# A change to a kernel

A Trainium2 kernel in raw Bass. Each change is traced through the code before it is run; then its result is given, and at the end why.

## The inputs

From the reference program:

~~~python
kernel_name = 'mk_adaln_d1_jaxref_r8_900f2b'
~~~

The reference program's inputs, by name, type and shape:

~~~text
L0_attn_x: float32 [8, 512, 128]
L0_attn_W_in: float32 [384, 128]
L0_attn_W_zxbcdt: float32 [772, 128]
L0_attn_conv_w: float32 [512, 4]
L0_attn_conv_b: float32 [512]
L0_attn_dt_bias: float32 [4]
L0_attn_A_log: float32 [4]
L0_attn_D_param: float32 [4]
L0_attn_norm_pre_w: float32 [128]
L0_attn_norm_gated_w: float32 [256]
L0_attn_W_out: float32 [128, 256]
L0_ffn_w_router: float32 [128, 8]
L0_ffn_w1: float32 [8, 128, 512]
L0_ffn_b1: float32 [8, 512]
L0_ffn_w2: float32 [8, 512, 128]
L0_ffn_b2: float32 [8, 128]
L0_c: float32 [8, 128]
L0_wmod: float32 [128, 768]
~~~

## The kernel

This version passes the check below. Parts that the changes do not touch are left out, as marked.

~~~python
import numpy as np
import concourse.bass as bass
from concourse import mybir
from contextlib import ExitStack
P = 128
F32 = mybir.dt.float32
ALU = mybir.AluOpType
ACT = mybir.ActivationFunctionType
AX = mybir.AxisListType.X
EPS = 1e-5
BIG = 1.0e30
WHOLE = 12582912.0
TOPK = 2
I32, U32 = mybir.dt.int32, mybir.dt.uint32
def wait(eng, sem, value):
    if isinstance(value, int) and value <= 0:
        return
    eng.wait_ge(sem, value)
def slots(eng, n, lag, body):
    for s in range(lag):
        body(s)
    with eng.Fori(lag, n) as s:
        body(s)
    for s in range(n, n + lag):
        body(s)
def few_slots(n, ahead, lag, body):
    for s in range(-ahead, n + lag):
        body(s, s % 2)
def inside(i, n):
    return not isinstance(i, int) or 0 <= i < n
def build(nc, x, W_in, W_z, conv_w, conv_b, dt_bias, A_log, D_param, norm_pre_w, norm_gated_w, W_out,
          w_router, w1, b1, w2, b2, c_in, wmod, consts, out):
    NB, T, D = x.shape
    NC = T // P
    NT = NB * NC
    NX = norm_gated_w.shape[0] // P
    DI = NX * P
    NH = A_log.shape[0]
    HD = DI // NH
    NBLK = NX + 2
    KC = conv_w.shape[1]
    NE, _, HID = w1.shape
    NK = HID // P
    XB0, DT0 = DI, DI + NBLK * P
    assert D == P and T == 512
    NTOK = NB * T
    RING = 8
    TILES = TOPK * NT + NE - 1
    C = layout(NB, NC, NE, TILES)
    h2_d = nc.dram_tensor("second_layernorm_rows", [NTOK, P], F32, kind="Internal").ap()
    res_d = nc.dram_tensor("expert_results", [TOPK * NTOK + TILES * P, P], F32, kind="Internal").ap()
    acs_d = nc.dram_tensor("summed_decay_rows", [NT * NH, P], F32, kind="Internal").ap()
    mod_d = nc.dram_tensor("modulation_rows", [2, NB, P], F32, kind="Internal").ap()
    with ExitStack() as ctx:
        def sb(name, shape, dt=F32):
            return ctx.enter_context(nc.sbuf_tensor(name, shape, dt))
        def pb(name, shape, dt=F32):
            return ctx.enter_context(nc.psum_tensor(name, shape, dt))
        def sem(name):
            return ctx.enter_context(nc.semaphore(name))
        x_sb = sb("x_sb", [P, NB, NC, P])
        hold = sb("hold", [P, 2 * NB * T])
        qT = hold[:, 0:NB * T].rearrange("p (b t) -> p b t", b=NB)
        hT = hold[:, NB * T:2 * NB * T].rearrange("p (b t) -> p b t", b=NB)
        res = hold[:, 0:2 * NB * T].rearrange("p (b k c d) -> p b k c d", k=TOPK, c=NC, d=P)
        w1_sb = sb("w1_sb", [P, NE, HID])
# ... lines 67 to 73 left out
        NR = NE * NK + NBLK + NX + 1 + NB
# ... lines 75 to 115 left out
        t1, t2, sq, rb = (big[:, i, :] for i in range(4, 8))
        hq = sb("hq", [P, 2, 2, T])
        xbcT = sb("xbcT", [P, 2, NBLK, T])
        wz_nat = xbcT[:, 0, 0:2, :].rearrange("p k (a d) -> p (k a) d", d=P)[:, 0:NX + NBLK, :]
        wmod_sb = xbcT[:, 1, 0:2, :].rearrange("p k t -> p (k t)")[:, 0:6 * P]
        acc = [big[:, j, :] for j in range(4)]
        cth = [sb("cth_a", [P, T])[:, :], sb("cth_b", [P, T])[:, :]]
        acsB = [big[:, 4, :], big[:, 5, :]]
        E4 = [big[:, 6, :], big[:, 7, :]]
        M4 = [sb("M4a", [P, NH * P]), sb("M4b", [P, NH * P])]
        xB = sb("xB", [P, NC, DI + P])
        Gm = sb("Gm", [P, P])
        xdt = sb("xdt", [P, 2, DI])
        xdec = sb("xdec", [P, 2, DI])
        xD = sb("xD", [P, 2, DI])
        zth = sb("zth", [P, 2, DI])
        zs = sb("zs", [P, 2, DI])
        yo = sb("yo", [P, DI])
        yd = sb("yd", [P, DI])
        ys = sb("ys", [P, DI])
        yz = sb("yz", [P, 2, DI])
        junk = sb("junk", [P, DI])
        ynT = sb("ynT", [P, 2, DI])
        gbd = hq[:, 0, :, :].rearrange("p a (b d) -> p (a b) d", d=P)
        wout_nat = zs[:, 0, :]
        dtT = zth[0:NB * NH, :, :].rearrange("p i d -> p (i d)")
        dts = xB[:, 0:2, :].rearrange("p c d -> p (c d)").rearrange("p (i n) -> p i n", i=6)
        state = sb("state", [P, 2, DI])
# ... lines 144 to 148 left out
        h2T = M4
        shB, scB = (xbcT[:, 0, 2 * i:2 * i + 2, :].rearrange("p k (a d) -> p (k a) d", d=P) for i in range(2))
        NP = 2 * NC
        NA = NT * NE
        def routed(i):
            return hold[:, i * NA:(i + 1) * NA].rearrange("p (a e) -> p a e", e=NE)
# ... lines 155 to 173 left out
        E_ = cth[0][:, 0:TILES]
        tb, tsel = (cth[1][:, i * TILES:(i + 1) * TILES] for i in range(2))
        tbT = cth[1][0:TILES, 2 * TILES:2 * TILES + P]
        t_exp = sb("t_exp", [1, TILES], I32)
        src_ix = sb("src_ix", [P, TILES], U32)
# ... lines 179 to 182 left out
        gT = big[:, 6:8, :]
        xtT = yz[:, 0, :].rearrange("p (i d) -> p i d", i=2)
        b1c = sb("b1c", [P, 4, NK])
        b2c = M4[0][:, :].rearrange("p (i d) -> p i d", i=4)
        yt = M4[1][:, :].rearrange("p (i d) -> p i d", i=4)
        bank = [pb(f"bank{i}", [P, 512]) for i in range(8)]
# ... lines 189 to 191 left out
        s_one, s_pre, s_prd, s_pra = sem("memsets_done"), sem("prep_pe"), sem("prep_dve"), sem("prep_act")
        s_gd, s_gm, s_ge = sem("gate_diag"), sem("gate_mm"), sem("gate_evac")
        s_ag = sem("stats_combined")
        s_st, s_stc, s_rs, s_rl2 = sem("stats_part"), sem("stats_done"), sem("rstd_ready"), sem("rstf_step")
        a_xh, a_T, a_ev, a_q, a_qr = sem("a_normalised"), sem("a_transposed"), sem("a_modulated"), sem("a_q"), sem("a_q_rot")
        a_t1, a_t2, a_rp, a_sq, a_n = sem("a_t1"), sem("a_t2"), sem("a_roped"), sem("a_squared"), sem("a_meansq")
        a_ln, a_ex, a_h = sem("a_ln"), sem("a_rms"), sem("a_h")
        a_d, a_de, a_dT, a_dc = sem("a_dt"), sem("a_dt_evac"), sem("a_dt_T"), sem("a_dt_done")
        s_da, s_dv, s_dp = sem("dt_act"), sem("dt_dve"), sem("dt_pe")
        s_hq = [sem("hq_even"), sem("hq_odd")]
        b_cv, b_acc, b_tap, b_tp, b_cth, b_cs = (sem("b_conv_proj"), sem("b_conv_first"), sem("b_conv_tap"),
                                                 sem("b_conv_sum"), sem("b_conv_tanh"), sem("b_conv_out"))
        b_T, b_Te, b_E, b_z, b_th, b_zs = (sem("b_T"), sem("b_T_evac"), sem("b_E"),
                                                      sem("b_z"), sem("b_z_tanh"), sem("b_zs"))
        b_St = sem("b_St")
        b_GS, b_Gm, b_M, b_xdt, b_xdec, b_xD = (sem("b_GS"), sem("b_Gm"), sem("b_M"), sem("b_xdt"), sem("b_xdec"), sem("b_xD"))
        b_sd, b_S, b_Y, b_yo, b_yd, b_ys, b_yz, b_ss = (sem("b_sdec"), sem("b_state"), sem("b_Y"), sem("b_yo"), sem("b_yd"),
                                                        sem("b_ysum"), sem("b_yz"), sem("b_ss"))
        b_rg, b_yT, b_yTe, b_O, b_xo, b_x2 = (sem("b_rg"), sem("b_yT"), sem("b_yT_evac"), sem("b_out"), sem("b_xo"),
                                             sem("b_x2"))
        s_acs, s_acT, s_acE, s_acD = sem("decay_sums"), sem("decay_sums_turned"), sem("decay_rows"), sem("decay_rows_stored")
# ... lines 213 to 235 left out
        LAG_Y, LAG_T, LAG_O = 2, 3, 4
        CONV0, CONV1, CONV_T, CONV2 = -7, -6, -5, -4
        def at(b, par, c, lag):
            db, cc = (c - lag) // NC, (c - lag) % NC
            b2 = b + db
            if not inside(b2, NB):
                return None
            return NC * b2 + cc, b2, (par + db) % 2, cc
        EARLY = NBLK
        def late(i):
            return None if i is None or (isinstance(i[0], int) and i[0] < EARLY) else i
        def run_b(slot, drain):
            def batch(b, par):
                for c in range(NC):
                    slot(b, par, c)
# ... lines 251 to 260 left out
        def phase_b(eng, slot, drain):
            for batch in run_b(slot, drain):
                with eng.Fori(1, NB // 2 - 1) as j:
                    batch(2 * j, 0)
                    batch(2 * j + 1, 1)
        def tiles(eng, stage):
            for u in range(-RING, RING):
                stage(u, u % RING)
            rounds = TILES // RING - 1
            with eng.Fori(1, rounds) as j:
                for u in range(RING):
                    stage(RING * j + u, u)
            for t in range(RING * rounds, TILES + RING):
                stage(t, t % RING)
        def tile(t, u, lag):
            return (t - lag, (u - lag) % RING) if inside(t - lag, TILES) else None
        def nth(t, u, ring):
            return t // ring if isinstance(t, int) else (t - u) * (RING // ring) // RING + u // ring
        def by_head(ap):
            return ap.rearrange("p (h q) -> p h q", h=NH)
        def per_head(ap, n):
            return ap.unsqueeze(2).broadcast_to([P, NH, n])
        def tokens(ap, b):
            return ap[:, bass.ds(b, 1), :].rearrange("p b t -> p (b t)")
        def chunk(ap, k):
            return ap[:, :, :, :].rearrange("p b c d -> p (b c) d")[:, bass.ds(k, 1), :].rearrange("p a d -> p (a d)")
        @block.sync
        def _(sp):
            for dst, src in ((cst[:, 0:3 * P], consts[:, 0:3 * P]), (rows[R_B1:R_CB, :], b1.rearrange("e (k p) -> (e k) p", p=P)),
                             (rows[R_CB:R_NG, :], conv_b.rearrange("(k p) -> k p", p=P)),
                             (rows[R_NG:R_NP, :], norm_gated_w.rearrange("(k p) -> k p", p=P)),
                             (rows[R_NP:R_C, :], norm_pre_w.rearrange("(k p) -> k p", p=P)),
                             (rows[R_C:NR, :], c_in)):
                sp.dma_start(dst, src).then_inc(s_cst, 16)
            for b in range(NB):
                sp.dma_start(x_sb[:, b, :, :], x[b, :, :].rearrange("(c p) d -> p c d", p=P)).then_inc(s_x[b], 16)
            sp.dma_start(cst[:, 3 * P:], consts[:, 3 * P:]).then_inc(s_cst2, 16)
            sp.wait_ge(s_x[NB - 1], 16)
            sp.dma_start(w1_sb[:, :, :], w1.rearrange("e d h -> d e h")).then_inc(s_moe, 16)
            sp.dma_start(w2_sb[:, :, :, :], w2.rearrange("e (k p) d -> p e k d", p=P)).then_inc(s_moe, 16)
            sp.dma_start(b2B[:, :, :], b2.rearrange("(a e) d -> a e d", a=1).broadcast_to([P, NE, P])).then_inc(s_moe, 16)
            sp.wait_ge(s_one, 1)
            sp.dma_start(wrz[:, NB * NE:(NB + 1) * NE], w_router).then_inc(s_moe, 16)
            sp.wait_ge(a_h, NB)
            sp.wait_ge(s_ge, NB)
            def fetch(b, par):
                wait(sp, b_z, NC * (b - 1))
                wait(sp, b_O, NC * (b - 1))
                for i, src in enumerate((hT, qT)):
                    sp.dma_start(hq[:, par, i, :], tokens(src, b)).then_inc(s_hq[par], 16)
            def spread(k, par):
                wait(sp, b_gap, k - 1)
                sp.dma_start(acsB[par], acs_d[bass.ds(NH * k, NH), :].rearrange("(a h) l -> a (h l)", a=1).broadcast_to([P, NH * P])
                             ).then_inc(b_row[par], 16)
            def batch_rows(b):
                for c in range(2, NC + 2):
                    spread(NC * b + c, c % 2)
            for par in range(2):
                fetch(par, par)
            sp.wait_ge(s_acE, 1)
            sp.dma_start(acs_d, acsT[:, :]).then_inc(s_acD, 16)
            sp.wait_ge(s_acD, 16)
            for par in range(2):
                spread(par, par)
            batch_rows(0)
            batch_rows(1)
            with sp.Fori(1, NB // 2 - 1) as j:
                for par in range(2):
                    fetch(2 * j + par, par)
                    batch_rows(2 * j + par)
            fetch(NB - 2, 0)
            batch_rows(NB - 2)
            fetch(NB - 1, 1)
            for c in range(2, NC):
                spread(NC * (NB - 1) + c, c % 2)
            sp.wait_ge(s_md, 16)
            sp.wait_ge(b_Y, NC * (NB - 1))
            for i, dst in enumerate((shB, scB)):
                sp.dma_start(dst, mod_d[i:i + 1, :, :].broadcast_to([P, NB, P])).then_inc(s_mb, 16)
            for g in range(NB // 2):
                sp.wait_ge(c_xm, 2 * g + 2)
                sp.dma_start(h2_d[g * NP * P:(g + 1) * NP * P, :].rearrange("(b p c) d -> p b (c d)", b=2, c=NC),
                             xm[g % 2].rearrange("p (b n) -> p b n", b=2)).then_inc(c_h2[g], 16)
# ... lines 344 to 355 left out
        def _(act):
            act.preload_act_table_set("natural_log_exp_and_others")
            for dst, src in ((win[:, :], W_in[0:P, :]),
                             (wmod_sb[:, :], wmod), (small[:, 0:NH], dt_bias.rearrange("(a h) -> a h", a=1)),
                             (small[:, NH:2 * NH], A_log.rearrange("(a h) -> a h", a=1)),
# ... lines 361 to 363 left out
                             (cw[:, :, :], conv_w.rearrange("(k p) t -> p k t", p=P))):
                act.dma_start(dst, src).then_inc(s_wts, 16)
            act.wait_ge(s_prd, 1)
            nc.scalar.activation(siluc[:, 0, :], cols[:, R_C:NR], ACT.Exp, scale=-1.0).then_inc(s_pra, 1)
# ... lines 368 to 376 left out
            def conv_first(n, j):
                act.wait_ge(b_cv, n + 1)
                wait(act, b_cs, n - 3)
                nc.scalar.activation(acc[j], bank[j % 2][:, :], ACT.Identity, scale=cwh[:, j, KC - 1:KC],
                                     bias=cbh[:, j:j + 1]).then_inc(b_acc, 1)
            def gates(b):
                act.wait_ge(s_gm, b + 1)
                o = bank[g_bank[b % 2]]
                for k in range(NX):
                    nc.scalar.activation(woB[:, b, k, :], o[:, k * P:(k + 1) * P], ACT.Copy,
                                         scale=cols[:, R_NG + k:R_NG + k + 1])
                nc.scalar.activation(gbB[:, b, :], o[:, NX * P:(NX + 1) * P], ACT.Copy).then_inc(s_ge, 1)
            def phase_a(s, par):
                if inside(s - 2, NB):
                    act.wait_ge(a_rp, s - 1)
                    wait(act, a_n, s - 2)
                    nc.scalar.activation(sq, tokens(qT, s - 2), ACT.Square).then_inc(a_sq, 1)
                if inside(s - 3, NB):
                    act.wait_ge(a_n, s - 2)
# ... lines 396 to 419 left out
            def slot(b, par, c):
                if i := at(b, par, c, LAG_Y):
                    k, _, _, cc = i
                    act.wait_ge(b_Y, k + 1)
                    wait(act, b_ys, k)
                    for h in range(NH):
                        head = slice(h * HD, (h + 1) * HD)
                        if cc:
                            ins = nc.scalar.activation(yo[:, head], bank[7][:, DI + h * HD:DI + (h + 1) * HD], ACT.Copy,
                                                       scale=dec[:, 1, bass.ds(NH * k + h, 1)])
                        elif h == 0:
                            ins = nc.scalar.activation(yo[:, :], xB[:, 0, 0:DI], ACT.Copy, scale=0.0)
                    ins.then_inc(b_yo, 1)
                if i := at(b, par, c, 0):
                    k, _, _, cc = i
                    act.wait_ge(b_T, k + 1)
                    wait(act, b_xD, k - 3)
                    wait(act, b_St, k - 3)
                    nc.scalar.activation(xB[:, cc, :], bank[2][:, 0:DI + P], ACT.Copy).then_inc(b_Te, 1)
                if i := at(b, par, c, LAG_T):
                    k, _, _, cc = i
                    act.wait_ge(b_yT, k + 1)
                    wait(act, b_O, k - 1)
                    nc.scalar.activation(ynT[:, cc % 2, :], bank[6][:, 0:DI], ACT.Copy).then_inc(b_yTe, 1)
                    wait(act, b_ms, k - 1)
                    nc.scalar.activation(junk[:, :], yz[:, cc % 2, :], ACT.Square, scale=float(DI) ** -0.5,
                                         accum_out=ss[:, cc % 2, :]).then_inc(b_ss, 1)
                if i := at(b, par, c, 0):
                    k, kb, _, cc = i
                    act.wait_ge(b_row[cc % 2], 16 * (2 * kb + cc // 2 + 1))
                    wait(act, b_M, k - 1)
                    for h in range(NH):
                        ins = nc.scalar.activation(E4[cc % 2][:, h * P:(h + 1) * P], acsB[cc % 2][:, h * P:(h + 1) * P], ACT.Abs,
                                                   bias=nacs[:, bass.ds(NH * k + h, 1)])
                    ins.then_inc(b_gap, 1)
                    act.wait_ge(b_z, k + 1)
                    wait(act, b_zs, k - 1)
                    nc.scalar.activation(zth[:, cc % 2, :], bank[4][:, 0:DI], ACT.Tanh).then_inc(b_th, 1)
                    act.wait_ge(b_gap, k + 1)
                    nc.scalar.activation(E4[cc % 2], E4[cc % 2], ACT.Exp, scale=-1.0).then_inc(b_E, 1)
                if i := at(b, par, c, CONV_T):
                    n, _, _, j = i
                    act.wait_ge(b_tp, n + 1)
                    wait(act, b_cs, n - 1)
                    nc.scalar.activation(cth[j % 2], acc[j], ACT.Tanh).then_inc(b_cth, 1)
                if i := late(at(b, par, c, CONV0)):
                    conv_first(i[0], i[3])
            act.wait_ge(s_dv, 4)
            def second_rstd(n, part):
                act.wait_ge(s_stc, n)
                nc.scalar.activation(lnv[:, part], mv[:, 1, part], ACT.Ln, bias=eps[:, 0:1]).then_inc(s_rl2, 1)
                act.wait_ge(s_rl2, n)
                nc.scalar.activation(rstd[:, part], lnv[:, part], ACT.Exp, scale=-0.5).then_inc(s_rs, 1)
            def columns(g):
                for i in range(2):
                    act.wait_ge(c_T, 2 * g + i + 1)
                    wait(act, c_lg, 2 * g + i - 1)
                    nc.scalar.activation(h2T[i][:, :], bank[i][:, :], ACT.Copy).then_inc(c_ev, 1)
            def drain(i):
                if i == 0:
                    act.preload_act_table_set("natural_log_exp_and_others")
                if i == 1:
                    second_rstd(2, slice(0, NT - NP))
# ... lines 483 to 507 left out
            for b in range(NB):
# ... lines 509 to 512 left out
                ins.then_inc(f_w, 1)
        @block.gpsimd
        def _(pool):
            nc.gpsimd.memset(ones[:, :], 1.0)
            nc.gpsimd.memset(nhalf[:, :], -0.5)
            nc.gpsimd.memset(wdtz[:, :], 0.0)
            nc.gpsimd.memset(wrz[:, 0:NB * NE], 0.0)
            nc.gpsimd.memset(wrz[:, (NB + 1) * NE:], 0.0)
            for e in range(NE):
                nc.gpsimd.memset(desc[:, e:e + 1], float(NE - e))
            nc.gpsimd.memset(eps[:, :], EPS).then_inc(s_one, 1)
            pool.wait_ge(s_prd, 13)
            for dst, g in ((gad, 2), (gbd, 5)):
                ins = nc.gpsimd.tensor_tensor(dst[:, :, :], ident.unsqueeze(1).broadcast_to([P, NB, P]),
                                              mod[:, g, :].unsqueeze(2).broadcast_to([P, NB, P]), ALU.mult)
            ins.then_inc(s_gd, 1)
            def phase_a(s, par):
                if inside(s - 3, NB):
                    pool.wait_ge(a_ex, s - 2)
                    nc.gpsimd.tensor_tensor(tokens(hT, s - 3), tokens(qT, s - 3), rb, ALU.mult).then_inc(a_h, 1)
                if inside(s - 1, NB):
                    pool.wait_ge(a_t2, s)
                    nc.gpsimd.tensor_tensor(tokens(qT, s - 1), t1, t2, ALU.add).then_inc(a_rp, 1)
            few_slots(NB, 1, 4, phase_a)
            pool.wait_ge(s_dv, 6)
            pool.wait_ge(s_prd, 3)
            def slot(b, par, c):
                if i := at(b, par, c, LAG_Y):
                    k, kb, _, cc = i
                    if cc in (1, 2):
                        pool.wait_ge(b_S, (NC - 1) * kb + cc)
                        nc.gpsimd.tensor_tensor(by_head(sdec[:, :]), by_head(state[:, (cc + 1) % 2, :]),
                                                per_head(dec[:, 2, bass.ds(NH * k, NH)], HD), ALU.mult).then_inc(b_sd, 1)
                if i := at(b, par, c, 1):
                    k, kb, _, cc = i
                    xv = by_head(xB[:, cc, 0:DI])
                    pool.wait_ge(b_Te, k + 1)
                    wait(pool, b_Y, k - 1)
                    nc.gpsimd.tensor_tensor(by_head(xdt[:, cc % 2, :]), xv,
                                            per_head(dt_[:, bass.ds(k, 1), :].rearrange("p a h -> p (a h)"), HD),
                                            ALU.mult).then_inc(b_xdt, 1)
                    if cc != NC - 1:
                        wait(pool, b_St, k - 1)
                        nc.gpsimd.tensor_tensor(by_head(xdec[:, cc % 2, :]), xv,
                                                per_head(dtdec[:, bass.ds(k, 1), :].rearrange("p a h -> p (a h)"), HD),
                                                ALU.mult).then_inc(b_xdec, 1)
                    wait(pool, b_yd, k - 1)
                    nc.gpsimd.tensor_tensor(by_head(xD[:, cc % 2, :]), xv, per_head(hb[:, 2 * NH:3 * NH], HD), ALU.mult
                                            ).then_inc(b_xD, 1)
                if i := at(b, par, c, 1):
                    k, _, _, cc = i
                    q = cc % 2
                    pool.wait_ge(b_E, k + 1)
                    pool.wait_ge(b_Gm, k + 1)
                    wait(pool, b_Y, k - 1)
                    nc.gpsimd.tensor_tensor(by_head(M4[q][:, :]), by_head(E4[q]),
                                            Gm[:, :].unsqueeze(1).broadcast_to([P, NH, P]), ALU.mult).then_inc(b_M, 1)
                if i := at(b, par, c, LAG_T):
                    k, _, _, cc = i
                    q = cc % 2
                    pool.wait_ge(b_ss, k + 1)
                    wait(pool, b_rg, k - 1)
                    nc.gpsimd.tensor_tensor(ms[:, q, :], ss[:, q, :], eps[:, :], ALU.add).then_inc(b_ms, 1)
                    pool.wait_ge(b_ms, k + 1)
                    wait(pool, b_xo, k - 1)
                    nc.gpsimd.tensor_tensor(rg[:, q, :], ms[:, q, :], nhalf[:, :], ALU.pow).then_inc(b_rg, 1)
                if i := at(b, par, c, LAG_Y):
                    k, _, _, cc = i
                    pool.wait_ge(b_yd, k + 1)
                    wait(pool, b_yz, k)
                    nc.gpsimd.tensor_tensor(ys[:, :], yo[:, :], yd[:, :], ALU.add).then_inc(b_ys, 1)
            def scale(g):
                for i in range(2):
                    pool.wait_ge(c_xh, 2 * g + i + 1)
                    x3 = xh2[g % 2][:, i * T:(i + 1) * T].rearrange("p (c d) -> p c d", d=P)
                    nc.gpsimd.tensor_tensor(x3, x3, scB[:, 2 * g + i:2 * g + i + 1, :].broadcast_to([P, NC, P]), ALU.mult
                                            ).then_inc(c_sx, 1)
            def drain(i):
                if i == 2:
                    pool.wait_ge(s_mb, 32)
                if i in (2, 3):
                    scale(i - 2)
            phase_b(pool, slot, drain)
            scale(NB // 2 - 2)
            scale(NB // 2 - 1)
            pool.wait_ge(s_cst2, 16)
            for g in range(TOPK * NT // 8):
                half = slice(8 * (g % 2), 8 * (g % 2) + 8)
                pool.wait_ge(t_tile, g + 1)
                nc.gpsimd.tensor_tensor(istile[:, half, :], istile[:, half, :],
                                        cst[:, C["ids"]][:, 8 * g:8 * g + 8].unsqueeze(2).broadcast_to([P, 8, TILES]), ALU.mult
                                        ).then_inc(t_num, 1)
            for g in range(NB // 2):
                pool.wait_ge(c_h2[g], 16)
            pool.wait_ge(t_src, 1)
            AHEAD = 4
            for t in range(TILES + AHEAD):
                if t < TILES:
                    wait(pool, e_T, t - RING + 1)
                    nc.gpsimd.indirect_dma_start(xt[:, t % RING, :], None, h2_d,
                                                 bass.IndirectOffsetOnAxis(src_ix[:, t:t + 1], 0)).then_inc(e_ld[t % RING], 16)
                if t >= AHEAD:
                    n = t - AHEAD
                    pool.wait_ge(e_y, n + 1)
                    nc.gpsimd.indirect_dma_start(res_d, bass.IndirectOffsetOnAxis(dst_ix[:, n:n + 1], 0), yt[:, n % 4, :], None
                                                 ).then_inc(e_sc[n % 4], 16)
            for b in range(NB):
                pool.wait_ge(f_sum, b + 1)
                nc.gpsimd.tensor_tensor(res[:, b, 1, :, :], res[:, b, 0, :, :], gbB[:, b:b + 1, :].broadcast_to([P, NC, P]),
                                        ALU.mult).then_inc(f_gb, 1)
        @block.vector
        def _(dve):
            X_FIRST = NB // 2 + 1
            dve.wait_ge(s_pre, 1)
            nc.vector.tensor_copy(cols[:, :], bank[0][:, 0:NR]).then_inc(s_prd, 1)
            def stats(b):
                for c in range(NC):
                    ins = nc.vector.bn_stats(st6[:, bass.ds(NC * b + c, 1), :].rearrange("p a m -> p (a m)"),
                                             x_sb[:, bass.ds(b, 1), c, :].rearrange("p b d -> p (b d)"))
                ins.then_inc(s_st, 1)
# ... lines 633 to 700 left out
            def normalise(b, xh):
                for c in range(NC):
                    ins = nc.vector.tensor_scalar(xh[:, c * P:(c + 1) * P],
                                                  x_sb[:, bass.ds(b, 1), c, :].rearrange("p b d -> p (b d)"),
                                                  mv[:, 0, bass.ds(NC * b + c, 1)],
                                                  rstd[:, bass.ds(NC * b + c, 1)], ALU.subtract, ALU.mult)
                return ins
            dve.wait_ge(s_rs, 1)
            def conv_taps(n, j):
                dve.wait_ge(b_acc, n + 1)
                for t in range(1, KC):
                    ins = nc.vector.scalar_tensor_tensor(out=acc[j][:, t:T], in0=bank[j % 2][:, 0:T - t],
                                                         scalar=cwh[:, j, KC - 1 - t:KC - t], in1=acc[j][:, t:T],
                                                         op0=ALU.mult, op1=ALU.add)
                    if t < KC - 1:
                        ins.then_inc(b_tap, 1)
                        dve.wait_ge(b_tap, (KC - 2) * n + t)
                ins.then_inc(b_tp, 1)
            dve.wait_ge(s_cst2, 16)
            def phase_a(s, par):
                if inside(s + 1, NB):
                    wait(dve, a_T, s)
                    normalise(s + 1, xh[:, 1 - par, :]).then_inc(a_xh, 1)
                if inside(s - 1, NB):
                    dve.wait_ge(a_q, s)
                    wait(dve, a_rp, s - 1)
                    nc.vector.tensor_tensor(t1, bank[1][:, :], ropeC, ALU.mult).then_inc(a_t1, 1)
                    dve.wait_ge(a_qr, s)
                    nc.vector.tensor_tensor(t2, bank[2][:, :], ropeS, ALU.mult).then_inc(a_t2, 1)
                if inside(s - NB - 1, EARLY):
                    conv_taps(s - NB - 1, s - NB - 1)
# ... lines 732 to 745 left out
            def link(ins):
                chain[0] += 1
                ins.then_inc(s_link, 1)
                dve.wait_ge(s_link, chain[0])
# ... lines 750 to 770 left out
            dve.wait_ge(s_dv, 6)
            def tap(i, t):
                n, _, _, j = i
                if t == 1:
                    dve.wait_ge(b_acc, n + 1)
                else:
                    dve.wait_ge(b_tap, (KC - 2) * n + t - 1)
                nc.vector.scalar_tensor_tensor(out=acc[j][:, t:T], in0=bank[j % 2][:, 0:T - t],
                                               scalar=cwh[:, j, KC - 1 - t:KC - t], in1=acc[j][:, t:T],
                                               op0=ALU.mult, op1=ALU.add).then_inc(b_tap if t < KC - 1 else b_tp, 1)
            def slot(b, par, c):
                conv = late(at(b, par, c, CONV1))
                if i := at(b, par, c, CONV2):
                    n, bw, wpar, j = i
                    dve.wait_ge(b_cth, n + 1)
                    wait(dve, b_T if j < NX else b_GS, NC * (bw - 1))
                    if j == NX + 1:
                        wait(dve, b_Y, NC * (bw - 1))
                    nc.vector.scalar_tensor_tensor(out=xbcT[:, wpar, j, :], in0=cth[j % 2], scalar=1.0, in1=acc[j],
                                                   op0=ALU.add, op1=ALU.mult).then_inc(b_cs, 1)
                if i := at(b, par, c, 1):
                    k, _, _, cc = i
                    dve.wait_ge(b_GS, k + 1)
                    wait(dve, b_M, k)
                    nc.vector.tensor_tensor(Gm[:, :], bank[5][:, 0:P], triI, ALU.mult).then_inc(b_Gm, 1)
                if conv:
                    tap(conv, 1)
                if i := at(b, par, c, 1):
                    k, _, _, cc = i
                    q = cc % 2
                    dve.wait_ge(b_th, k + 1)
                    wait(dve, b_yz, k - 1)
                    nc.vector.scalar_tensor_tensor(out=zs[:, q, :], in0=zth[:, q, :], scalar=1.0, in1=bank[4][:, 0:DI],
                                                   op0=ALU.add, op1=ALU.mult).then_inc(b_zs, 1)
                if i := at(b, par, c, LAG_Y):
                    k, kb, _, cc = i
                    dve.wait_ge(b_Y, k + 1)
                    wait(dve, b_ys, k)
                    dve.wait_ge(b_xD, k + 1)
                    dve.wait_ge(b_yo, k + 1)
                    nc.vector.tensor_tensor(yd[:, :], bank[7][:, 0:DI], xD[:, cc % 2, :], ALU.add).then_inc(b_yd, 1)
                if conv:
                    tap(conv, 2)
                if i := at(b, par, c, LAG_Y):
                    k, kb, _, cc = i
                    if cc != NC - 1:
                        dve.wait_ge(b_St, k + 1)
                    if cc == 0:
                        nc.vector.tensor_copy(state[:, 0, :], bank[5][:, P:P + DI]).then_inc(b_S, 1)
                    elif cc != NC - 1:
                        dve.wait_ge(b_sd, (NC - 2) * kb + cc)
                        nc.vector.tensor_tensor(state[:, cc % 2, :], sdec[:, :], bank[5][:, P:P + DI], ALU.add).then_inc(b_S, 1)
                if conv:
                    tap(conv, 3)
                if i := at(b, par, c, LAG_Y):
                    k, _, _, cc = i
                    q = cc % 2
                    dve.wait_ge(b_ys, k + 1)
                    wait(dve, b_yT, k - 1)
                    wait(dve, b_ss, k - 1)
                    nc.vector.tensor_tensor(yz[:, q, :], ys[:, :], zs[:, q, :], ALU.mult).then_inc(b_yz, 1)
                if i := at(b, par, c, LAG_O):
                    k, _, _, cc = i
                    dve.wait_ge(b_O, k + 1)
                    dve.wait_ge(b_rg, k + 1)
                    nc.vector.scalar_tensor_tensor(out=xo[:, :], in0=bank[6][:, 2 * P:3 * P], scalar=rg[:, cc % 2, 0:1],
                                                   in1=chunk(x_sb, k), op0=ALU.mult, op1=ALU.add).then_inc(b_xo, 1)
                if i := at(b, par, c, LAG_O + 1):
                    k, _, _, cc = i
                    dve.wait_ge(b_x2, k + 1)
# ... lines 841 to 846 left out
            def norm(g):
                wait(dve, c_xm, 2 * g - 2)
                for i in range(2):
                    normalise(2 * g + i, xh2[g % 2][:, i * T:(i + 1) * T]).then_inc(c_xh, 1)
            def shift(g):
                for i in range(2):
                    b, part = 2 * g + i, slice(i * T, (i + 1) * T)
                    dve.wait_ge(c_sx, b + 1)
                    wait(dve, c_T, b - 3)
                    if g > 1:
                        dve.wait_ge(c_h2[g - 2], 16)
                    nc.vector.tensor_tensor(xm[g % 2][:, part].rearrange("p (c d) -> p c d", d=P),
                                            xh2[g % 2][:, part].rearrange("p (c d) -> p c d", d=P),
                                            shB[:, b:b + 1, :].broadcast_to([P, NC, P]), ALU.add).then_inc(c_xm, 1)
            def drain(i):
                if i == 0:
                    mean_var(2, slice(0, NT - NP), NB + NT - NP)
                if i == 2:
                    dve.wait_ge(s_rs, 2)
                    norm(0)
                if i == 3:
                    norm(1)
                    dve.wait_ge(s_mb, 32)
                    shift(0)
# ... lines 871 to 879 left out
            def link(ins):
                nlink[0] += 1
                ins.then_inc(c_link, 1)
                dve.wait_ge(c_link, nlink[0])
            def bc(a):
                return a.unsqueeze(2).broadcast_to([P, a.shape[1], NE])
            def per_expert(a, n):
                return a.unsqueeze(1).broadcast_to([P, n, NE])
            def first_of(src, i):
                link(nc.vector.tensor_reduce(top[:, i, :], src, AX, ALU.max))
                link(nc.vector.tensor_tensor(eq, src, bc(top[:, i, :]), ALU.is_equal))
                link(nc.vector.tensor_tensor(eq, eq, per_expert(desc[:, :], NT), ALU.mult))
                link(nc.vector.tensor_reduce(pick[:, :], eq, AX, ALU.max))
                link(nc.vector.tensor_tensor(oh[:, i, :, :], eq, bc(pick[:, :]), ALU.is_equal))
# ... lines 894 to 997 left out
        def _(pe):
# ... lines 999 to 1015 left out
            def conv_proj(n, b, j):
                wait(pe, b_tp, n - 1)
                nc.tensor.matmul(bank[j % 2][:, :], wzT[:, XB0 + j * P:XB0 + (j + 1) * P], tokens(hT, b),
                                 start=True, stop=True).then_inc(b_cv, 1)
            def gates(b):
                if b == 0:
                    pe.wait_ge(s_gd, 1)
                wait(pe, s_ge, b - 1)
                o = bank[g_bank[b % 2]]
                for k in range(NX):
                    nc.tensor.matmul(o[:, k * P:(k + 1) * P], wout_nat[:, k * P:(k + 1) * P], gad[:, b, :], start=True, stop=True)
                nc.tensor.matmul(o[:, NX * P:(NX + 1) * P], ones[:, :], gbd[:, b, :], start=True, stop=True).then_inc(s_gm, 1)
            def phase_a(s, par):
# ... lines 1029 to 1044 left out
                if inside(s - 4, NB):
                    pe.wait_ge(a_h, s - 3)
                    nc.tensor.matmul(bank[4][0:NB * NH, :], wdtz[:, (NB - s + 4) * NH:(2 * NB - s + 4) * NH],
                                     tokens(hT, s - 4), start=(s == 4), stop=(s == NB + 3)).then_inc(a_d, 1)
                if inside(s - 1, NB):
                    gates(s - 1)
# ... lines 1051 to 1062 left out
            dA = dtA[:, :, :].rearrange("p a h -> p (a h)")
            for i, m in enumerate((triS, triI, ones[:, :])):
                mm = nc.tensor.matmul(bank[5][:, i * NT * NH:(i + 1) * NT * NH], m, dA, start=True, stop=True)
            mm.then_inc(s_dp, 1)
            pe.wait_ge(s_acs, 1)
            nc.tensor.transpose(bank[4][:, 0:P], acs[:, :], ident).then_inc(s_acT, 1)
            def slot(b, par, c):
                if i := at(b, par, c, LAG_Y):
                    k, kb, kpar, cc = i
                    q = cc % 2
                    pe.wait_ge(b_M, k + 1)
                    pe.wait_ge(b_xdt, k + 1)
                    wait(pe, b_yd, k)
                    for h in range(NH):
                        mm = nc.tensor.matmul(bank[7][:, h * HD:(h + 1) * HD], M4[q][:, h * P:(h + 1) * P],
                                              xdt[:, q, h * HD:(h + 1) * HD], start=True, stop=True)
                    if cc:
                        pe.wait_ge(b_S, (NC - 1) * kb + cc)
                        mm = nc.tensor.matmul(bank[7][:, DI:2 * DI], xbcT[:, kpar, NX + 1, cc * P:(cc + 1) * P],
                                              state[:, (cc + 1) % 2, :], start=True, stop=True)
                    mm.then_inc(b_Y, 1)
                    wait(pe, b_Gm, k + 1)
                    wait(pe, b_S, (NC - 1) * kb + cc)
                    if cc != NC - 1:
                        pe.wait_ge(b_xdec, (NC - 1) * kb + cc + 1)
                        mm = nc.tensor.matmul(bank[5][:, P:P + DI], xB[:, cc, DI:DI + P], xdec[:, q, :], start=True, stop=True)
                        mm.then_inc(b_St, 1)
                    else:
                        pe.sem_inc(b_St, 1)
                if i := at(b, par, c, 1):
                    k, kb, kpar, cc = i
                    wait(pe, b_Gm, k)
                    tok = slice(cc * P, (cc + 1) * P)
                    nc.tensor.matmul(bank[5][:, 0:P], xbcT[:, kpar, NX, tok], xbcT[:, kpar, NX + 1, tok],
                                     start=True, stop=True).then_inc(b_GS, 1)
                if i := at(b, par, c, 0):
                    k, kb, kpar, cc = i
                    tok = slice(cc * P, (cc + 1) * P)
                    if cc == 0:
                        pe.wait_ge(b_cs, NBLK * (kb + 1))
                    wait(pe, b_Te, k)
                    for i in range(NX + 1):
                        mm = nc.tensor.transpose(bank[2][:, i * P:(i + 1) * P], xbcT[:, kpar, i, tok], ident)
                    mm.then_inc(b_T, 1)
                if i := at(b, par, c, LAG_T):
                    k, _, _, cc = i
                    pe.wait_ge(b_yz, k + 1)
                    wait(pe, b_x2, k - 1)
                    for i in range(NX):
                        mm = nc.tensor.transpose(bank[6][:, i * P:(i + 1) * P], yz[:, cc % 2, i * P:(i + 1) * P], ident)
                    mm.then_inc(b_yT, 1)
                if i := at(b, par, c, 0):
                    k, kb, kpar, cc = i
                    tok = slice(cc * P, (cc + 1) * P)
                    if cc == 0:
                        pe.wait_ge(s_hq[kpar], 16 * kb + 32 - 16 * kpar)
                    wait(pe, b_zs, k)
                    nc.tensor.matmul(bank[4][:, 0:DI], hq[:, kpar, 0, tok], wzT[:, 0:DI], start=True, stop=True).then_inc(b_z, 1)
                if i := late(at(b, par, c, CONV0)):
                    conv_proj(i[0], i[1], i[3])
                if i := at(b, par, c, LAG_O):
                    k, kb, kpar, cc = i
                    nxt = at(b, par, c, LAG_T)
                    pe.wait_ge(b_yTe, k + 2 if nxt else k + 1)
                    if not nxt:
                        wait(pe, b_x2, k)
                    for i in range(NX):
                        nc.tensor.matmul(bank[6][:, 2 * P:3 * P], ynT[:, cc % 2, i * P:(i + 1) * P],
                                         woB[:, bass.ds(kb, 1), i, :].rearrange("p b d -> p (b d)"),
                                         start=(i == 0), stop=(i == NX - 1))
                    nc.tensor.matmul(bank[6][:, 3 * P:4 * P], hq[:, kpar, 1, cc * P:(cc + 1) * P], tokens(gad, kb),
                                     start=True, stop=True).then_inc(b_O, 1)
            def turn(g):
                for i in range(2):
# ... lines 1137 to 1194 left out
INPUTS = ["x", "W_in", "W_z", "conv_w", "conv_b", "dt_bias", "A_log", "D_param", "norm_pre_w", "norm_gated_w", "W_out",
          "w_router", "w1", "b1", "w2", "b2", "c_in", "wmod"]
NAMES = {"x": "L0_attn_x", "W_in": "L0_attn_W_in", "W_z": "L0_attn_W_zxbcdt", "conv_w": "L0_attn_conv_w",
# ... lines 1198 to 1201 left out
def layout(NB, NC, NE, TILES):
    T, parts, at = NC * P, {}, 3 * P
    for name, n in (("cos", T), ("sin", T), ("ids", TOPK * NB * NC), ("lane", P), ("tile", TILES), ("nobody", TILES),
                    ("steps", NB * NC), ("upto", NE * NE)):
        parts[name] = slice(at, at + n)
        at += n
    parts["all"] = slice(0, at)
    return parts
def constants(NB, T, NE):
    NTOK, NT, NC = NB * T, NB * T // P, T // P
    TILES = TOPK * NT + NE - 1
# ... lines 1213 to 1215 left out
    cos = np.tile(np.cos(ang), (P // 4, 1))
    sin = np.tile(np.concatenate([-np.sin(ang), np.sin(ang)]), (P // 8, 1))
    e = np.arange(NE)
    def rows(a):
        return np.broadcast_to(a, (P, a.shape[-1]))
# ... lines 1221 to 1228 left out
def kernel(**inputs):
    import concourse.bacc as bacc
    from concourse.bass_utils import run_bass_kernel_spmd
    nc = bacc.Bacc("TRN2", target_bir_lowering=False, num_devices=1)
    arrays = {n: np.ascontiguousarray(inputs[NAMES[n]]) for n in INPUTS}
    arrays["consts"] = constants(*arrays["x"].shape[:2], arrays["w1"].shape[0])
    args = {n: nc.dram_tensor(n, a.shape, mybir.dt.from_np(a.dtype), kind="ExternalInput").ap() for n, a in arrays.items()}
    out = nc.dram_tensor("out", arrays["x"].shape, F32, kind="ExternalOutput").ap()
    build(nc, out=out, **args)
    r = run_bass_kernel_spmd(nc, [arrays], core_ids=[0])
    return r.results[0]["out"]
~~~

## The check

Each version is built for the chip and then run in the instruction-level simulator with its race detector on. The run must end, and the outputs must be finite and agree with the reference within bounds. A version can fail by a data race, a semaphore race, a deadlock, NaN or inf, wrong values, a read of memory that it has not written, or a refusal by the build. The simulator fills memory that was never written with NaN and refuses most reads of bytes that still belong to an earlier tile.

## Change 1, to the kernel above

~~~diff
--- before.py
+++ after.py
@@ -131,7 +131,6 @@
         zth = sb("zth", [P, 2, DI])
         zs = sb("zs", [P, 2, DI])
         yo = sb("yo", [P, DI])
-        yd = sb("yd", [P, DI])
         ys = sb("ys", [P, DI])
         yz = sb("yz", [P, 2, DI])
         junk = sb("junk", [P, DI])
@@ -198,7 +197,7 @@
         a_ln, a_ex, a_h = sem("a_ln"), sem("a_rms"), sem("a_h")
         a_d, a_de, a_dT, a_dc = sem("a_dt"), sem("a_dt_evac"), sem("a_dt_T"), sem("a_dt_done")
         s_da, s_dv, s_dp = sem("dt_act"), sem("dt_dve"), sem("dt_pe")
-        s_hq = [sem("hq_even"), sem("hq_odd")]
+        s_hq, s_q = [sem("h_even"), sem("h_odd")], [sem("q_even"), sem("q_odd")]
         b_cv, b_acc, b_tap, b_tp, b_cth, b_cs = (sem("b_conv_proj"), sem("b_conv_first"), sem("b_conv_tap"),
                                                  sem("b_conv_sum"), sem("b_conv_tanh"), sem("b_conv_out"))
         b_T, b_Te, b_E, b_z, b_th, b_zs = (sem("b_T"), sem("b_T_evac"), sem("b_E"),
@@ -303,35 +302,34 @@
             sp.dma_start(wrz[:, NB * NE:(NB + 1) * NE], w_router).then_inc(s_moe, 16)
             sp.wait_ge(a_h, NB)
             sp.wait_ge(s_ge, NB)
-            def fetch(b, par):
-                wait(sp, b_z, NC * (b - 1))
-                wait(sp, b_O, NC * (b - 1))
-                for i, src in enumerate((hT, qT)):
-                    sp.dma_start(hq[:, par, i, :], tokens(src, b)).then_inc(s_hq[par], 16)
+            def fetch(b, par, i):
+                wait(sp, b_O if i else b_z, NC * (b - 1))
+                sp.dma_start(hq[:, par, i, :], tokens((hT, qT)[i], b)).then_inc((s_q if i else s_hq)[par], 16)
             def spread(k, par):
                 wait(sp, b_gap, k - 1)
                 sp.dma_start(acsB[par], acs_d[bass.ds(NH * k, NH), :].rearrange("(a h) l -> a (h l)", a=1).broadcast_to([P, NH * P])
                              ).then_inc(b_row[par], 16)
-            def batch_rows(b):
-                for c in range(2, NC + 2):
-                    spread(NC * b + c, c % 2)
             for par in range(2):
-                fetch(par, par)
+                for i in range(2):
+                    fetch(par, par, i)
             sp.wait_ge(s_acE, 1)
             sp.dma_start(acs_d, acsT[:, :]).then_inc(s_acD, 16)
             sp.wait_ge(s_acD, 16)
-            for par in range(2):
-                spread(par, par)
-            batch_rows(0)
-            batch_rows(1)
+            def ahead(b, par):
+                spread(NC * b + 0, 0)
+                fetch(b + 1, 1 - par, 0)
+                spread(NC * b + 1, 1)
+                spread(NC * b + 2, 0)
+                spread(NC * b + 3, 1)
+                fetch(b + 1, 1 - par, 1)
+            for c in range(NC):
+                spread(c, c % 2)
+            ahead(1, 1)
             with sp.Fori(1, NB // 2 - 1) as j:
                 for par in range(2):
-                    fetch(2 * j + par, par)
-                    batch_rows(2 * j + par)
-            fetch(NB - 2, 0)
-            batch_rows(NB - 2)
-            fetch(NB - 1, 1)
-            for c in range(2, NC):
+                    ahead(2 * j + par, par)
+            ahead(NB - 2, 0)
+            for c in range(NC):
                 spread(NC * (NB - 1) + c, c % 2)
             sp.wait_ge(s_md, 16)
             sp.wait_ge(b_Y, NC * (NB - 1))
@@ -460,8 +458,8 @@
                 if i := at(b, par, c, CONV_T):
                     n, _, _, j = i
                     act.wait_ge(b_tp, n + 1)
-                    wait(act, b_cs, n - 1)
-                    nc.scalar.activation(cth[j % 2], acc[j], ACT.Tanh).then_inc(b_cth, 1)
+                    wait(act, b_cs, n)
+                    nc.scalar.activation(bank[3][:, :], acc[j], ACT.Tanh).then_inc(b_cth, 1)
                 if i := late(at(b, par, c, CONV0)):
                     conv_first(i[0], i[3])
             act.wait_ge(s_dv, 4)
@@ -556,7 +554,7 @@
                         nc.gpsimd.tensor_tensor(by_head(xdec[:, cc % 2, :]), xv,
                                                 per_head(dtdec[:, bass.ds(k, 1), :].rearrange("p a h -> p (a h)"), HD),
                                                 ALU.mult).then_inc(b_xdec, 1)
-                    wait(pool, b_yd, k - 1)
+                    wait(pool, b_ys, k - 1)
                     nc.gpsimd.tensor_tensor(by_head(xD[:, cc % 2, :]), xv, per_head(hb[:, 2 * NH:3 * NH], HD), ALU.mult
                                             ).then_inc(b_xD, 1)
                 if i := at(b, par, c, 1):
@@ -578,9 +576,10 @@
                     nc.gpsimd.tensor_tensor(rg[:, q, :], ms[:, q, :], nhalf[:, :], ALU.pow).then_inc(b_rg, 1)
                 if i := at(b, par, c, LAG_Y):
                     k, _, _, cc = i
-                    pool.wait_ge(b_yd, k + 1)
-                    wait(pool, b_yz, k)
-                    nc.gpsimd.tensor_tensor(ys[:, :], yo[:, :], yd[:, :], ALU.add).then_inc(b_ys, 1)
+                    pool.wait_ge(b_yo, k + 1)
+                    pool.wait_ge(b_xD, k + 1)
+                    wait(pool, b_yd, k)
+                    nc.gpsimd.tensor_tensor(ys[:, :], yo[:, :], xD[:, cc % 2, :], ALU.add).then_inc(b_ys, 1)
             def scale(g):
                 for i in range(2):
                     pool.wait_ge(c_xh, 2 * g + i + 1)
@@ -786,7 +785,7 @@
                     wait(dve, b_T if j < NX else b_GS, NC * (bw - 1))
                     if j == NX + 1:
                         wait(dve, b_Y, NC * (bw - 1))
-                    nc.vector.scalar_tensor_tensor(out=xbcT[:, wpar, j, :], in0=cth[j % 2], scalar=1.0, in1=acc[j],
+                    nc.vector.scalar_tensor_tensor(out=xbcT[:, wpar, j, :], in0=bank[3][:, :], scalar=1.0, in1=acc[j],
                                                    op0=ALU.add, op1=ALU.mult).then_inc(b_cs, 1)
                 if i := at(b, par, c, 1):
                     k, _, _, cc = i
@@ -802,15 +801,13 @@
                     wait(dve, b_yz, k - 1)
                     nc.vector.scalar_tensor_tensor(out=zs[:, q, :], in0=zth[:, q, :], scalar=1.0, in1=bank[4][:, 0:DI],
                                                    op0=ALU.add, op1=ALU.mult).then_inc(b_zs, 1)
+                if conv:
+                    tap(conv, 2)
                 if i := at(b, par, c, LAG_Y):
                     k, kb, _, cc = i
                     dve.wait_ge(b_Y, k + 1)
-                    wait(dve, b_ys, k)
-                    dve.wait_ge(b_xD, k + 1)
-                    dve.wait_ge(b_yo, k + 1)
-                    nc.vector.tensor_tensor(yd[:, :], bank[7][:, 0:DI], xD[:, cc % 2, :], ALU.add).then_inc(b_yd, 1)
-                if conv:
-                    tap(conv, 2)
+                    dve.wait_ge(b_ys, k + 1)
+                    nc.vector.tensor_tensor(bank[4][:, DI:2 * DI], bank[7][:, 0:DI], ys[:, :], ALU.add).then_inc(b_yd, 1)
                 if i := at(b, par, c, LAG_Y):
                     k, kb, _, cc = i
                     if cc != NC - 1:
@@ -825,10 +822,10 @@
                 if i := at(b, par, c, LAG_Y):
                     k, _, _, cc = i
                     q = cc % 2
-                    dve.wait_ge(b_ys, k + 1)
+                    dve.wait_ge(b_yd, k + 1)
                     wait(dve, b_yT, k - 1)
                     wait(dve, b_ss, k - 1)
-                    nc.vector.tensor_tensor(yz[:, q, :], ys[:, :], zs[:, q, :], ALU.mult).then_inc(b_yz, 1)
+                    nc.vector.tensor_tensor(yz[:, q, :], bank[4][:, DI:2 * DI], zs[:, q, :], ALU.mult).then_inc(b_yz, 1)
                 if i := at(b, par, c, LAG_O):
                     k, _, _, cc = i
                     dve.wait_ge(b_O, k + 1)
@@ -1115,7 +1112,7 @@
                     k, kb, kpar, cc = i
                     tok = slice(cc * P, (cc + 1) * P)
                     if cc == 0:
-                        pe.wait_ge(s_hq[kpar], 16 * kb + 32 - 16 * kpar)
+                        pe.wait_ge(s_hq[kpar], 8 * kb + 16 - 8 * kpar)
                     wait(pe, b_zs, k)
                     nc.tensor.matmul(bank[4][:, 0:DI], hq[:, kpar, 0, tok], wzT[:, 0:DI], start=True, stop=True).then_inc(b_z, 1)
                 if i := late(at(b, par, c, CONV0)):
@@ -1124,6 +1121,8 @@
                     k, kb, kpar, cc = i
                     nxt = at(b, par, c, LAG_T)
                     pe.wait_ge(b_yTe, k + 2 if nxt else k + 1)
+                    if cc == 0:
+                        pe.wait_ge(s_q[kpar], 8 * kb + 16 - 8 * kpar)
                     if not nxt:
                         wait(pe, b_x2, k)
                     for i in range(NX):
~~~

### Trace

1. Hunks in order.
 - `yd` loses its SBUF tensor.
 - `s_hq` now counts h rows only; new `s_q` pair counts q rows.
 - SP: `fetch(b, par, i)` is split by half; `batch_rows` is replaced by `ahead`, which mixes `spread` and `fetch`.
 - ACT: conv tanh goes to `bank[3]` instead of `cth`, with `wait(act, b_cs, n)`.
 - Pool: `xD` waits `b_ys`; `ys` becomes `yo + xD`, with waits on `b_yo`, `b_xD`, `b_yd`.
 - DVE: conv output reads `bank[3]`; `tap(conv, 2)` moves up; the sum `bank[7] + ys` goes to `bank[4][:, DI:2 * DI]`, and `yz` reads it there.
 - PE: new `s_hq` threshold at z, added `s_q` wait at the output projection.

2. Sizes. `bank[6]` holds `0:DI` beside `2 * P:3 * P`, and `xB` transposes fill `bank[2][:, 0:DI + P]`; `wz_nat`, `yz` viewed as two T/2 halves, and `bank[7][:, DI:2 * DI]` fit DI = 256, NX = 2, NC = 4. `bank[4][:, DI:2 * DI]` is then columns 256 to 511, inside the 512 fp32 of one bank. No out-of-bounds access; SBUF use shrinks.

3. Semaphore counts at SP. Even batch b has had b/2 + 1 h fetches, so 16·(b/2+1) = 8b + 16: b=0 gives 16, b=2 gives 32. Odd b gives 8b + 8: b=1 gives 16, b=3 gives 32. `8 * kb + 16 - 8 * kpar` matches both. The same holds for `s_q`. Can two fetches on one semaphore be in flight together? `fetch(2, 0, 0)` waits `b_z >= 4`, and z of chunk 0 already waited for the first 16. For q, `b_O >= 4` plays that part. These waits also protect the overwritten `hq` half.

4. Row coverage. Initial spreads are 0..3; `ahead(1)` does 4..7 and fetches batch 2; the loop covers batches 2..NB-3 and fetches up to NB-2; `ahead(NB - 2)` fetches NB-1; the last loop spreads NB-1. Each chunk once, parity `c % 2`. `spread(k)` waits `b_gap >= k - 1`, so chunk k-2 has been read from `acsB[par]`.

5. Could SP block the rows? The q fetch in `ahead(1)` waits `b_O >= 4`, so chunk 3's output, at slot 7. The next row, chunk 8, is needed at slot 8. Chunk 3's output needs no row beyond 7, and 7 was issued before. The h fetch after `spread(4)` waits z of chunk 3, earlier still. No cycle.

6. `bank[3]`. Tanh of block n waits `b_cs >= n`, so block n-1's reader is finished before the overwrite, and the reader waits `b_cth >= n + 1`. ACT write and DVE read therefore alternate. No printed slot code touches bank 3 otherwise; parts of phase_a and slot are left out, which leaves that unseen. One PSUM input with `acc[j]` in SBUF is legal for VectorE.

7. `ys` and `xD`. `ys(k)` waits `yo(k)` and `xD(k)`, and `yd(k-1)` for the overwrite. `xD(k)` overwrites the slot of k-2 after `b_ys >= k - 1`. ACT's `yo` still waits `b_ys >= k`. PE's next `bank[7]` write waits `b_yd >= k`, and `yd` follows `ys`, which follows `yo`, so both readers of bank 7 are covered.

8. Does DVE waiting on Pool close a ring? In slot s DVE waits `ys(s-2)`; Pool reaches it after M(s-1), which needs `Gm(s-1)`, issued earlier in DVE's slot s, and `E(s-1)` from ACT slot s-1. Pool also needs `ss(s-3)`, which needs `yT(s-3)` on PE, which needs `yz(s-3)` from DVE slot s-1. `rg(s-3)` needs `xo(s-5)`, also slot s-1. The graph goes backwards; no deadlock appears.

9. Now `bank[4]`. Its high half has one writer, DVE, and one reader, DVE, with `dve.wait_ge(b_yd, k + 1)` between. But the low half is written by PE: `wait(pe, b_zs, k)` then `matmul(bank[4][:, 0:DI], ...)`, and read by ACT's Tanh after `b_z`. The question is whether those are kept apart from DVE's new accesses, since the Trainium skill's PSUM page states that two engines on one bank and quadrant collide even at disjoint columns.

10. Take slot 10. DVE order: `zs(9)`, tap 2, `yd(8)` writing columns 256:512 of bank 4, then the state update, tap 3, `yz(8)` reading them. PE order: Y(8), St(8), GS(9), T(10), yT(7) which waits `b_yz >= 8`, i.e. `yz(7)`, then z(10), which waits `b_zs >= 10`, i.e. `zs(9)`. So `zs(9)` releases z(10) exactly when DVE moves toward `yd(8)`.

11. Is there another edge? `yd(8)` waits `b_Y >= 9` and `b_ys >= 9`. Y(8) precedes z(10) on PE, so it does not place z(10) before `yd(8)`. `ys(8)` needs `yo(8)`, `xD(8)` and Pool's earlier slot work, including `E(9)`, which follows z(9), not z(10). In the other direction z(10) needs only `yz(7)` and `zs(9)`. The first PE wait implying `yz(8)` is yT(8), in slot 11, and `yd(8)` itself is awaited at Y(9), also slot 11. Neither precedes z(10).

12. So PE's write to bank 4 is unordered with both DVE accesses, on all 128 partitions. ACT's Tanh of z(10) needs `b_z >= 11` and `b_zs >= 9`, and is not ordered with `yd(8)` or `yz(8)` either. The first trip shows the same pattern: slot 2 has z(2) released by `zs(1)` while `yd(0)` follows on DVE.

13. The untouched code treats banks as the unit: before St it waits `b_Gm >= k + 1` though Gm reads other columns of bank 5, and `b_yTe` is awaited at `k + 2` so that ACT's read of other columns in bank 6 ends first. Bank 4 receives no such wait in the diff.

14. Remaining items: `yz` has one PSUM input and `yd` one PSUM input, both with fp32 outputs, so legal. z's `start=True` clears bits over the bank but not data, so the sum's values would survive by themselves.

15. Weighing: counts, liveness and legality hold. The fault is the new tenant of bank 4, with z(s) against `yd(s-2)` and `yz(s-2)` in every slot. The forecast is a PSUM bank conflict reported as a race, early in phase B.

Verdict before the run: it fails with a data race (chance of passing: 10 in 100).

### Result

The version failed with a data race.

~~~text
PsumBankConflict: PSUM bank conflict (core 0): DVE WRITE(bank4) and the earlier PE WRITE(bank4) both use PSUM bank 4, partitions 0-31, and nothing orders them: the earlier instruction is PE instruction #141 and engine DVE is only synchronized with PE instructions through #137.
Prior Instruction I-6322 :  PE Matmult wait:S[b_zs]>=2 out=[dt.float32@bank4_set:[[512, 128], [1, 256]]] in=[dt.float32@wzT_set:[[768, 128], [1, 256]], dt.float32@hq_set+256:[[2048, 128], [1, 128]]] start_tensor_calc=True stop_tensor_calc=True tile_size=(128, 128) tile_position=(0, 0)  update:S[b_z]++1
Current Instruction I-3616 : DVE TensorTensor wait:S[b_ysum]>=1 out=[dt.float32@bank4_set+256:[[512, 128], [1, 256]]] in=[dt.float32@bank7_set:[[512, 128], [1, 256]], dt.float32@ys_set:[[256, 128], [1, 256]]] op=AluOpType.add  update:S[b_yd]++1
~~~

## Trying a fix

Step 12 found it: PE #141, waiting b_zs >= 2, is z(2), and the DVE add waiting b_ysum >= 1 is yd(0), in bank 4. The sum can replace its input in bank 7, whose next PE write must then wait for yz.

~~~diff
--- before.py
+++ after.py
@@ -808,5 +808,5 @@
                     dve.wait_ge(b_Y, k + 1)
                     dve.wait_ge(b_ys, k + 1)
-                    nc.vector.tensor_tensor(bank[4][:, DI:2 * DI], bank[7][:, 0:DI], ys[:, :], ALU.add).then_inc(b_yd, 1)
+                    nc.vector.tensor_tensor(bank[7][:, 0:DI], bank[7][:, 0:DI], ys[:, :], ALU.add).then_inc(b_yd, 1)
                 if i := at(b, par, c, LAG_Y):
                     k, kb, _, cc = i
@@ -826,5 +826,5 @@
                     wait(dve, b_yT, k - 1)
                     wait(dve, b_ss, k - 1)
-                    nc.vector.tensor_tensor(yz[:, q, :], bank[4][:, DI:2 * DI], zs[:, q, :], ALU.mult).then_inc(b_yz, 1)
+                    nc.vector.tensor_tensor(yz[:, q, :], bank[7][:, 0:DI], zs[:, q, :], ALU.mult).then_inc(b_yz, 1)
                 if i := at(b, par, c, LAG_O):
                     k, _, _, cc = i
@@ -1070,5 +1070,5 @@
                     pe.wait_ge(b_M, k + 1)
                     pe.wait_ge(b_xdt, k + 1)
-                    wait(pe, b_yd, k)
+                    wait(pe, b_yz, k)
                     for h in range(NH):
                         mm = nc.tensor.matmul(bank[7][:, h * HD:(h + 1) * HD], M4[q][:, h * P:(h + 1) * P],
~~~

Bank 7 passes from Y(k) to yo(k), ys(k), yd(k) and yz(k), each awaited, then to Y(k+1) through b_yz. That wait is met by DVE's preceding slot and needs nothing later from PE, so no ring appears. The in-place add keeps one PSUM input. The remaining risk is bank 3 or bank 7 in left-out lines, where the first stop may have hidden another conflict. Chance of passing: 86 in 100.

The patched version passed the check.

The run confirms that the three edits together close the conflict; the patched version was not run on a chip. The patch cures the fault. It gives up the overlap of the next Y with `yz`, since PE now waits for `b_yz` rather than `b_yd`, and the change's use of bank 4. Keeping bank 4 and adding `wait(pe, b_yz, k - 1)` before z is another place to mend, not run. The forecast's risk in left-out lines did not show. In the try's chain for bank 7, `ys(k)` is only a link in the order: it runs on Pool, which cannot access PSUM, and reads `yo` and `xD`.

## Why change 1 failed

Two engines on one PSUM bank and quadrant need an order even at disjoint columns; the check's message and the Trainium skill's PSUM page both give that rule. Before the change `yd` lay in SBUF, and in the phase B slots bank 4 held only z, its accesses kept apart by `b_z`, `b_th` and `b_zs`.

A chip is exposed too: the page says the overlap raises `PSUM_COLLISION` and mostly drops the VectorE write. Not run there.

The trace in hindsight. Steps 10 to 12 decided it; step 12 names the reported first pair.

Step 15 is false in "in every slot": `LAG_Y` is 2, so slots 0 and 1 have no `yd`, and the last two sums run when no z is left. Step 2 is false in "`yz` viewed as two T/2 halves": the printed view cuts `yz[:, 0, :]`, 256 columns, into two of 128, not 256.

Step 6 left bank 3 open on left-out lines; the patched version passes with the change's lines for `bank[3]`, the split fetches and `ys` as they were. The message shows 256-column operands, confirming DI = 256, which step 2 had assumed.

To carry over. When a temporary moves from SBUF into unused columns of a PSUM bank, check every other engine's access to that bank in the same 32-partition quadrants, whatever its columns, and find the wait, or the chain of waits, that orders each one with the new write and the new read.
